# A change to a kernel

A Trainium2 kernel in raw Bass. Each change is traced through the code before it is run; then its result is given, and at the end why.

## The inputs

The reference program's inputs, by name, type and shape:

~~~text
L0_attn_x: float32 [4, 512, 512]
L0_attn_Wq: float32 [512, 512]
L0_attn_bq: float32 [512]
L0_attn_Wk: float32 [512, 512]
L0_attn_bk: float32 [512]
L0_attn_Wv: float32 [512, 512]
L0_attn_bv: float32 [512]
L0_attn_Wo: float32 [512, 512]
L0_attn_bo: float32 [512]
L0_ffn_W_base: float32 [512, 512]
L0_ffn_b_base: float32 [512]
L0_ffn_lora_A: float32 [16, 8, 512]
L0_ffn_lora_B: float32 [16, 512, 8]
L0_ffn_router_W: float32 [16, 512]
L0_ffn_router_b: float32 [16]
L0_ffn_domain_prior: float32 [16]
L0_ffn_active: int32 [4]
L0_c: float32 [4, 512]
L0_wmod: float32 [512, 3072]
~~~

## The kernel

This version passes the check below. Parts that the changes do not touch are left out, as marked.

~~~python
import concourse.bass as bass
from concourse import mybir
from concourse.alu_op_type import AluOpType as ALU
from contextlib import ExitStack
F32 = mybir.dt.float32
F32R = mybir.dt.float32r
BF16 = mybir.dt.bfloat16
I32 = mybir.dt.int32
ACT = mybir.ActivationFunctionType
AX_X = mybir.AxisListType.X
B, L, D, H = 4, 512, 512, 32
HD = D // H
KT = D // 128
QB = L // 128
FT = KT
NU = B * FT
SLOTS = 12
VW = HD + 1
E_TOT, E_ACT, RANK = 16, 4, 8
EZ = RANK + 1
ZR = E_ACT * RANK
NEG = -3.0e38
EPS = 1e-5
# ... lines 24 to 42 left out
def aux_plan(ft, last):
    fills, slots, ends = [], [[] for _ in range(SLOTS)], []
    for kinds, first, final in aux_fills(ft, last):
# ... lines 46 to 48 left out
        while high - low > 1:
            level = (low + high) // 2
            fits = sum(max(0, level - c) for c in SLOT_COST[first:final + 1]) >= whole
            low, high = (low, level) if fits else (level, high)
        k, room = first, max(0, high - SLOT_COST[first])
        for f, n, c in products:
            while room < c // 2 and k < final:
# ... lines 56 to 62 left out
def fill_base(o, last):
# ... lines 64 to 66 left out
    return FILLS_0 + FILLS_B * (o // FT) + sum(units[:o % FT])
FILLS_B = 20
PRE_FILLS = 2
FILLS_0 = 8
ALL_FILLS = fill_base(FT - 1, True) + FILLS_B * (B - 1) + 2
def at(b, per_batch, offset):
    return b * per_batch + offset
def adaln_block_kernel(nc, x, WqT, WkT, WvT, bqkv_cols, WoT, bo, WbT, b_base, loraAT, loraBT, bias_prior, active,
                       cT, wmod, out):
    ao_dram = nc.dram_tensor("ao_dram", [B * L, D], F32, kind="Internal").ap()
    ar_dram = nc.dram_tensor("ar_dram", [D, ZR + E_ACT], F32, kind="Internal").ap()
    br_dram = nc.dram_tensor("br_dram", [ZR, D], F32, kind="Internal").ap()
    rp_dram = nc.dram_tensor("rp_dram", [1, 2 * E_ACT], F32, kind="Internal").ap()
    x_rows = x.rearrange("b t c -> (b t) c")
    gate_dram = nc.dram_tensor("gate_dram", [2, D // 128, 32, 128], F32, kind="Internal").ap()
    ctx = ExitStack()
    with ctx:
        def sb(name, shape, dt=F32, stack=ctx):
            return stack.enter_context(nc.sbuf_tensor(name, shape, dt))
        def sem(name):
            return ctx.enter_context(nc.semaphore(name))
        ident = sb("ident", [128, 128])
        modT = sb("modT", [128, 4, KT, B])
        bcol = sb("bcol", [128, 3, KT])
# ... lines 91 to 97 stand in the diff
            WK = [sb(f"WK{i}", [128, KT, D], F32R, pa) for i in range(2)]
            WV = [sb(f"WV{i}", [128, KT, D], F32R, pa) for i in range(2)]
            HT = [sb(f"HT{i}", [128, KT, L], F32R, pa) for i in range(2)]
            QS = sb("QS", [128, FT, 4, L], F32R, pa)
            KS = sb("KS", [128, FT, 4, L], F32R, pa)
            PR = sb("PR", [128, 2, 4, P_LEN], F32, pa)
            V = sb("V", [128, QB, H, VW], F32, pa)
            XH = sb("XH", [128, QB, D], F32, pa)
            QE = sb("QE", [128, 2, L], F32R, pa)
            KE = sb("KE", [128, 2, L], F32R, pa)
            HF = sb("HF", [128, 2, L], F32, pa)
            OE = sb("OE", [128, L], F32, pa)
            AO = sb("AO", [128, 2, QB, 128], F32, pa)
            tri = sb("tri", [128, L], BF16, pa)
            MB = sb("MB", [128, 2, 2 * QB, 2], F32, pa)
            NM = sb("NM", [128, 2 * QB, 2, 2], F32R, pa)
            MT = sb("MT", [8, L], F32R, pa)
# ... lines 115 to 121 left out
        X1 = sb("X1", [128, 2, QB, D], F32, pbs)
        AT = [sb(f"AT{i}", [128, KT, L], F32R, pbs) for i in range(2)]
        HF2 = sb("HF2", [128, 2, L], F32, pbs)
        T1 = sb("T1", [128, 2, D], F32, pbs)
        XH2 = sb("XH2", [128, QB, D], F32, pbs)
        H2 = [[sb(f"H2_{n}_{i}", [128, KT, L], F32R, pbs) for i in range(2)] for n in range(2)]
        ZST = sb("ZST", [98, L], F32R, pbs)
        ZTs = sb("ZTs", [128, L], F32, pbs)
# ... lines 130 to 134 left out
        AL = sb("AL", [128, 4, QB, E_ACT], F32, pbs)
# ... lines 136 to 139 left out
        ARW = sb("ARW", [128, KT, ZR + E_ACT], F32, pbs)
        BO = sb("BO", [128, D], F32, pbs)
        G1 = sb("G1", [128, 2, 128], F32, pbs)
        RPB = sb("RPB", [128, E_ACT, 2], F32, pbs)
# ... lines 144 to 164 left out
        s_st, s_ag, s_eps, s_rstd, s_xh = (sem(n) for n in ("s_st", "s_ag", "s_eps", "s_rstd", "s_xh"))
        s_mx = [sem(f"s_mx{h}") for h in range(2)]
        s_mxf = [sem(f"s_mxf{h}") for h in range(2)]
        s_st_ = [sem(f"s_st_{h}") for h in range(2)]
# ... lines 169 to 172 left out
        s_pj = sem("s_pj")
# ... lines 174 to 182 left out
        s_tb, s_bh, s_bl, s_z2 = sem("s_tb"), sem("s_bh"), sem("s_bl"), sem("s_z2")
        s_bf = [sem("s_bf0"), sem("s_bf1")]
        s_w, s_t1, s_x1, s_st2, s_ag2, s_ep2, s_rs2, s_xh2 = (sem(n) for n in (
            "s_w", "s_t1", "s_x1", "s_st2", "s_ag2", "s_ep2", "s_rs2", "s_xh2"))
        s_gbo, s_xb, s_f, s_t2, s_y = (sem(n) for n in ("s_gbo", "s_xb", "s_f", "s_t2", "s_y"))
# ... lines 188 to 194 left out
        def wait_apart(eng, sems, count):
            if not isinstance(count, int):
# ... lines 197 to 212 left out
        def pe_score_fill(pe, b, o, k):
# ... lines 214 to 216 left out
            for h in range(2):
                pe.wait_ge(s_ex[h], at(b, 48, 12 * o + k))
                for i, off in [[(0, 0)], [(1, 0), (3, 384)], [(2, 0)]][s]:
                    n = L - 128 * i
                    mm = nc.tensor.matmul(ST[h][:, off:off + n], KS[rows(h, 50), f, j, i * 128:(i + 1) * 128],
                                          QS[rows(h, 50), f, j, 128 * i:L], start=True, stop=True)
                mm.then_inc(s_st_[h], 1)
        def pe_max_transpose(pe, b, e):
            pe.wait_ge(s_nm, at(b, 8, e + 1))
            if not (isinstance(b, int) and 8 * b + e < 1):
# ... lines 227 to 232 left out
        def pe_pv(pe, b, g, blocks):
            f, gi = (g // 2) % 4, g % 2
            if 0 in blocks:
# ... lines 236 to 238 left out
                for n in range(2):
                    pe.wait_ge(s_pjf[n], at(b, 10, 10 * bb + FILLS_0 // 2 + (0 if f < 2 else 4)))
            for i in blocks:
                for h4 in range(4):
                    head = 8 * f + 4 * (h4 // 2) + 2 * gi + h4 % 2
                    mm = nc.tensor.matmul(PO[32 * h4:32 * h4 + VW, 128 * i:L], V[:, i, head, :],
                                          PR[:, gi, h4, BLK_OFF[i]:BLK_OFF[i] + L - 128 * i],
# ... lines 246 to 248 left out
        def pe_out_transpose(pe, b, g):
            pe.wait_ge(s_oe, at(b, 8, g + 1))
            pe.wait_ge(s_mtd, min(b * 8 + g + 3, 2 * NU) if isinstance(b, int) else at(b, 8, g + 3))
# ... lines 252 to 255 left out
        def pe_aux_products(pe, b, kind, arg, fill, products):
            dst = PJ[fill % 2]
            n_all = COST[kind][0]
            for n in products:
                if n == 0:
                    pe.wait_ge(s_pjf[fill % 2], at(b, 10, fill // 2))
                if kind in "qk":
                    W = WQ if kind == "q" else WK
                    kt, (wi, hi) = n // 3, [(0, 0), (0, 1), (1, 0)][n % 3]
                    mm = nc.tensor.matmul(dst[:, :], W[wi][:, kt, arg * 128:(arg + 1) * 128], HT[hi][:, kt, :],
# ... lines 266 to 272 left out
                elif kind == "x":
                    mm = nc.tensor.transpose(dst[:, n * 128:(n + 1) * 128], XH[:, n, arg * 128:(arg + 1) * 128],
                                             ident[:, :])
                else:
                    kt, c = n // 4, n % 4
                    col = (arg % 2) * D + 128 * c
                    mm = nc.tensor.matmul(dst[32 * c:32 * c + B, 0:128], silu_c[:, 3, kt, :], wm_late[:, kt, col:col + 128],
                                          start=(kt == 0), stop=(kt == KT - 1))
                if n == n_all - 1:
                    mm.then_inc(s_pj, 1)
# ... lines 283 to 296 left out
        def pe_slot(pe, b, o, k, last=False):
            final = last and o == 3
            if o < 0:
                pe_aux(pe, b, o, k, last)
            if not final:
# ... lines 302 to 306 left out
            if k == 7 and not final:
                pe_max_transpose(pe, b, 2 * o + 2)
            first = isinstance(b, int) and 4 * b + o <= 0
# ... lines 310 to 319 left out
            if final and k in FINAL:
                pe_step(pe, FINAL[k])
        def act_q(act, b, kind, o, fill):
            E, bi, s_hi, s_prev = (QE, 0, s_qhi, s_q) if kind == "q" else (KE, 1, s_khi, s_k)
            f = o % 4
            act.wait_ge(s_pj, at(b, FILLS_B, fill + 1))
            if not (isinstance(b, int) and 4 * b + o == 0):
# ... lines 327 to 329 left out
        def act_v(act, b, vh, tt, fill):
            act.wait_ge(s_pj, at(b, FILLS_B, fill + 1))
# ... lines 332 to 334 left out
        def act_x(act, b, up, kt, fill):
            act.wait_ge(s_pj, at(b, FILLS_B, fill + 1))
            nc.scalar.activation(HT[0][:, kt, :], PJ[fill % 2][:, :], ACT.Identity,
                                 scale=mod_col(1, kt, b, up), bias=mod_col(0, kt, b, up)).then_inc(s_hh, 1)
        def mod_col(which, kt, b, up):
            bb = b + up
            return modT[:, which, kt, bb:bb + 1] if isinstance(bb, int) else modT[:, which, kt, bass.ds(bb, 1)]
        def act_m(act, b, arg, fill):
            act.wait_ge(s_pj, at(b, FILLS_B, fill + 1))
# ... lines 344 to 348 left out
        def act_exp(act, b, o, k):
# ... lines 350 to 353 left out
            for h in range(2):
                act.wait_ge(s_st_[h], at(b, 48, 12 * o + k + 1))
# ... lines 356 to 361 left out
        def ended(o, k, last):
            o, k = (o, k - 1) if k else (o - 1, SLOTS - 1)
# ... lines 364 to 368 left out
        def act_slot(act, b, o, k, last=False):
            final = last and o == 3
            first = isinstance(b, int) and 4 * b + o <= 0
# ... lines 372 to 377 left out
            if k == 7 and not final:
# ... lines 379 to 383 left out
            if final and k in FINAL:
                act_step(act, FINAL[k])
# ... lines 386 to 399 left out
        def dve_max(dve, b, o, k):
            jj, s = (k // 3) % 2, k % 3
            for h in range(2):
                wait_apart(dve, [s_mx[h]], at(b, 48, 12 * o + k + 1))
                for qb, off in [[(3, 0)], [(2, 0), (0, 384)], [(1, 0)]][s]:
                    n = (qb + 1) * 128
                    last = nc.vector.tensor_tensor_reduce(
                        out=MX[h][:, off:off + n], in0=MX[h][:, off:off + n], in1=tri[:, L - n:L], scale=1.0, scalar=NEG,
                        op0=ALU.add, op1=ALU.max, accum_out=MB[:, k // 6, 2 * qb + h, jj:jj + 1])
                last.then_inc(s_mxf[h], 1)
        def dve_neg_max(dve, b, e):
# ... lines 411 to 413 left out
            nc.vector.tensor_scalar(NM[:, :, 0, :], MB[:, e % 2, :, :], -1.0, None, ALU.mult).then_inc(s_nmh, 1)
            dve.wait_ge(s_nmh, at(b, 8, e + 1))
            nc.vector.scalar_tensor_tensor(NM[:, :, 1, :], MB[:, e % 2, :, :], -1.0, NM[:, :, 0, :].bitcast(F32), ALU.mult,
                                           ALU.subtract).then_inc(s_nm, 1)
        def dve_out(dve, b, g):
# ... lines 419 to 427 left out
            nc.vector.tensor_tensor(dst, view[:, :, :, 0:HD], RD[:, :, :].unsqueeze(3).to_broadcast([128, 2 * QB, 2, HD]),
                                    ALU.mult).then_inc(s_od, 1)
        def dve_aux(dve, b, kind, arg, fill, oo):
            if kind in "qk":
# ... lines 432 to 434 left out
                nc.vector.scalar_tensor_tensor(E[:, 1, :], PJ[fill % 2][:, :], bcol[:, bi, o % 4:o % 4 + 1],
                                               E[:, 0, :].bitcast(F32), ALU.add, ALU.subtract)\
                    .then_inc(s_pjf[fill % 2], 1)
            elif kind == "x":
# ... lines 439 to 441 left out
                dve.wait_ge(s_hl, at(b, 4, n - 1))
                nc.vector.tensor_scalar(HF[:, arg % 2, :], PJ[fill % 2][:, :], mod_col(1, arg, b, up), mod_col(0, arg, b, up),
                                        ALU.mult, ALU.add).then_inc(s_pjf[fill % 2], 1)
        def dve_stats(dve, b, n, tt):
            if tt == 0:
                dve.wait_ge(s_xl, at(b, 16, 16 * n + 16))
                if not (isinstance(b, int) and b + n == 0):
                    dve.wait_ge(s_xh, at(b, 4, 4 * n))
            nc.vector.bn_stats(lnw[:, tt, :], XH[:, tt, :]).then_inc(s_st, 1)
        def dve_aggregate(dve, b, n):
            wait_apart(dve, [s_st], at(b, 4, 4 * n + 4))
# ... lines 453 to 462 stand in the diff
            final = last and o == 3
            if not final:
                dve_max(dve, b, o + 1, k)
            if k % 6 == 5 and not final:
                dve_neg_max(dve, b, 2 * (o + 1) + k // 6)
            if k == 5 and not first:
                dve_out(dve, b, 2 * o - 1)
            if k == 11 and o >= 0:
                dve_out(dve, b, 2 * o)
            for kind, arg, fill, oo in ended(o, k, last):
                dve_aux(dve, b, kind, arg, fill, oo)
            if final and k in FINAL and k < 9:
                dve_step(dve, FINAL[k])
            if final and k >= 10:
# ... lines 477 to 489 stand in the diff
            for i in range(QB):
                part = PR[:, gi, jj::2, BLK_OFF[i]:BLK_OFF[i] + 128]
# ... lines 492 to 500 stand in the diff
                nc.gpsimd.tensor_tensor(HT[1][:, arg, :], HF[:, arg % 2, :], HT[0][:, arg, :].bitcast(F32), ALU.subtract)\
                    .then_inc(s_hl, 1)
        def pool_slot(pool, b, o, k, last=False):
            final = last and o == 3
            if last and o == 2 and k == 0:
                pool_losel(pool)
            for kind, arg, fill, oo in ended(o, k, last):
# ... lines 508 to 519 stand in the diff
                pool.wait_ge(s_lh, part + 1)
                nc.gpsimd.tensor_tensor((WO, WB)[w][1][:, kt, :], raw_late[:, w, kt, :],
                                        (WO, WB)[w][0][:, kt, :].bitcast(F32), ALU.subtract).then_inc(s_ll, 1)
        def sp_heads(sp, b, kind, o, fill):
            E, S, s_rows, parts = (QE, QS, s_q, (0, 1, 0)) if kind == "q" else (KE, KS, s_k, (0, 0, 1))
            f = o % 4
            sp.wait_ge(s_pjf[fill % 2], at(b, 10, fill // 2 + 1))
            for r, part in enumerate(parts):
                for h in range(2):
                    sp.dma_start(S[64 * h + 16 * r:64 * h + 16 * r + 16, f, :, :].rearrange("p j t -> p (j t)")
                                 .bitcast(F32), E[64 * h:64 * h + 64, part, :].bitcast(F32)).then_inc(s_rows[f], 16)
        def sp_max_rows(sp, b, e):
# ... lines 532 to 534 left out
                sp.dma_start(QS[64 * h + SHIFT_ROWS:64 * h + SHIFT_ROWS + 2, f, 2 * gi:2 * gi + 2, :]
                             .rearrange("p j t -> p (j t)").bitcast(F32), MT[4 * h:4 * h + 4, :].bitcast(F32)).then_inc(s_mrow[gi], 16)
        def sp_store_ao(sp, b, o):
            f, bb = o % 4, b + o // 4
            sp.wait_ge(s_od, at(b, 8, 2 * o + 3))
            rows_ = ao_dram[bass.ds(bb * L, L), :] if not isinstance(bb, int) else ao_dram[bb * L:(bb + 1) * L, :]
            sp.dma_start(rows_.rearrange("(q p) c -> p q c", p=128)[:, :, f * 128:(f + 1) * 128],
                         AO[:, f % 2, :, :]).then_inc(s_ao[f % 2], 16)
        def sp_load_x(sp, b, n):
            bb = b + n
            rows_ = x[bb, :, :] if isinstance(bb, int) else x[bass.ds(bb, 1), :, :].rearrange("a t c -> (a t) c")
            sp.dma_start(XH[:, :, :], rows_.rearrange("(q p) c -> p q c", p=128)).then_inc(s_xl, 16)
# ... lines 547 to 555 stand in the diff
                sp_max_rows(sp, b, 2 * o + 2)
            for kind, arg, fill, oo in ended(o, k, last):
                if kind in "qk":
# ... lines 559 to 566 stand in the diff
                    .then_inc(s_wml, 16)
                for w, src in enumerate((WoT, WbT)):
                    sp.dma_start(raw_late[:, w, :, :], src.rearrange("(t p) c -> p t c", p=128)).then_inc(s_rawl, 16)
            if last and o == 2 and k == 2:
                sp_load_lora(sp)
                for h in range(2):
                    sp.wait_ge(s_st_[h], 12 * (NU - 2))
                sp_load_attention(sp, 0)
                sp_load_attention(sp, 1)
            if last and o == 2 and k == 10:
                sp.wait_ge(s_pj, fill_base(3, True) + FILLS_B * b)
                sp.dma_start(wm_late[:, :, :], wmod[:, 4 * D:6 * D].rearrange("(t p) c -> p t c", p=128))\
                    .then_inc(s_wml, 16)
            if final and k == 0:
                sp_store_gate(sp, 0)
                sp_load_gate(sp, 0, 0)
                sp_load_gate(sp, 0, 1)
                for h in range(2):
                    sp.wait_ge(s_st_[h], 12 * (NU - 1))
                for tt in range(QB):
                    sp_load_residual(sp, 0, tt)
            if final and k == 10:
                sp_store_gate(sp, 1)
                sp_load_gate(sp, 1, 0)
                sp_load_gate(sp, 1, 1)
        def phase_a(eng, slot):
            for n in range(-SLOTS, 6):
                slot(eng, 0, n // SLOTS, n % SLOTS)
            with eng.Fori(0, B - 1) as b:
                for n in range(6, 4 * SLOTS + 6):
                    slot(eng, b, n // SLOTS, n % SLOTS)
            for n in range(6, 4 * SLOTS):
                slot(eng, B - 1, n // SLOTS, n % SLOTS, last=True)
        SLICES = [(WQ, 0, 128), (WK, 0, 128), (WQ, 128, D), (WK, 128, D), (WV, 0, D)]
        raw_of = {id(W): r for W, r in zip((WQ, WK, WV), raw_w)}
        XB = [*MX, *ST]
        FINAL = {2 + kt: ("T", 0, kt) for kt in range(KT)} | {9: ("W", 0, 0), 10: ("W", 0, 1)}
        STEPS = [("W", 0, 3), ("M", 0)] + [("T", 1, kt) for kt in range(KT)] + [("L", 0), ("W", 1, 0)] + \
            [("X", 0, kt) for kt in range(KT)]
        for n in range(B):
            w = [[("W", n + 1, tt)] for tt in range(QB)] if n + 1 < B else [[], [("F", n, 0)], [("F", n, 1)], []]
            if n == 0:
                w[0] = []
            tiles = [("T", n + 2, kt) for kt in range(KT)] if n + 2 < B else []
            tiles += [("X", n + 1, kt) for kt in range(KT)] if n + 1 < B else []
            t = [tiles[a:c] for a, c in ([(0, 2), (2, 4), (4, 6), (6, 8)] if n + 2 < B else [(0, 0), (0, 1), (1, 3), (3, 4)])]
            STEPS += w[0] + [("ZT", n)] + w[1] + [("ZN", n)] + w[2] + w[3]
            STEPS += ([("F", n, 0)] if n + 1 < B else []) + [("ZS", n)] + t[0] + ([("F", n, 1)] if n + 1 < B else [])
            STEPS += [("FL", n, 0), ("FL", n, 1)] + t[1]
            STEPS += [("F", n, 2), ("FL", n, 2)] + t[2] + [("F", n, 3), ("FL", n, 3)] + t[3]
        TILES = [s for s in [*FINAL.values(), *STEPS] if s[0] in "TX"]
        TB, YW, YF, ZB, ZN = bank[0:2], bank[6:8], bank[4:6], bank[2], bank[3]
        def tile_of(kind, n, kt):
            return TILES.index((kind, n, kt))
        def pe_tile(pe, kind, n, kt):
            src = AON[:, n % 2, :, :] if kind == "T" else XH2
            if (kind, n, kt) == ("T", 0, 0):
                for h in range(2):
                    pe.wait_ge(s_mxf[h], 12 * NU)
            if kind == "T":
                pe.wait_ge(s_ald[n % 2], 16 * (n // 2 + 1))
            else:
                pe.wait_ge(s_xh2, QB * (n + 1))
            i = tile_of(kind, n, kt)
# ... lines 631 to 634 left out
            mm.then_inc(s_tb, 1)
# ... lines 636 to 643 left out
        def pe_phase_b(pe):
            for step in STEPS:
                pe_step(pe, step)
        def pe_step(pe, step):
            kind, n = step[0], step[1]
            if kind == "M":
                for h in range(2):
                    pe.wait_ge(s_ex[h], 12 * NU)
# ... lines 652 to 654 left out
            if kind in "TX":
                pe_tile(pe, kind, n, step[2])
            if kind == "W":
                tt = step[2]
# ... lines 659 to 662 left out
                else:
                    pe.wait_ge(s_t1, i - 1)
                pe_products(pe, YW[i % 2], AT, WO, tt, lambda kt: pe.wait_ge(s_bl, tile_of("T", n, kt) + 1), True)\
                    .then_inc(s_w, 1)
            if kind == "ZT":
# ... lines 668 to 670 left out
                for kt in range(KT):
                    pe.wait_ge(s_bl, tile_of("X", n, kt) + 1)
# ... lines 673 to 676 left out
            if kind == "F":
                i = QB * n + step[2]
                if i == 0:
                    pe.wait_ge(s_oe, 2 * NU)
                    pe.wait_ge(s_od, 2 * NU + 1)
                pe.wait_ge(s_t2, i - 1 if i > 1 else 0)
                pe_products(pe, YF[i % 2], H2[n % 2], WB, step[2], None, False)
            if kind == "FL":
                i = QB * n + step[2]
# ... lines 686 to 688 left out
                nc.tensor.matmul(YF[i % 2][:, :], ZST[:, step[2] * 128:(step[2] + 1) * 128], BT[:, :], start=False,
# ... lines 690 to 703 left out
        def act_tile(act, kind, n, kt):
            i = tile_of(kind, n, kt)
            act.wait_ge(s_tb, i + 1)
# ... lines 707 to 712 left out
        def act_phase_b(act):
            for step in STEPS:
                act_step(act, step)
        def act_step(act, step):
            kind, n = step[0], step[1]
            if kind in "TX":
                if step == ("X", 0, 0):
                    act.wait_ge(s_z2, 3)
                act_tile(act, kind, n, step[2])
# ... lines 722 to 732 left out
        def dve_tile(dve, kind, n, kt):
            i = tile_of(kind, n, kt)
            dve.wait_ge(s_bh, i + 1)
            dve.wait_ge(s_bl, i - 1 if i > 1 else 0)
            if kind == "T":
                op = nc.vector.tensor_scalar(HF2[:, i % 2, :], TB[i % 2][:, :], bcol[:, 2, kt:kt + 1], None, ALU.add)
            else:
                op = nc.vector.tensor_scalar(HF2[:, i % 2, :], TB[i % 2][:, :], modT[:, 3, kt, n:n + 1],
                                             modT[:, 2, kt, n:n + 1], ALU.mult, ALU.add)
            op.then_inc(s_bf[i % 2], 1)
        def dve_gate(dve, g):
# ... lines 744 to 747 left out
            nc.vector.tensor_scalar(G1[:, 0, :], MOD[:, row, :], 0.0, 2.0, ALU.is_ge, ALU.mult).then_inc(s_gate, 1)
            nc.vector.scalar_tensor_tensor(G1[:, 1, :], MOD[:, row, :], -1.0, MOD[:, row, :], ALU.mult, ALU.max)\
                .then_inc(s_gate, 1)
            dve.wait_ge(s_gate, 4 * g + 2)
            nc.vector.tensor_scalar(G1[:, 0, :], G1[:, 0, :], 1.0, None, ALU.subtract).then_inc(s_gate, 1)
            dve.wait_ge(s_gate, 4 * g + 3)
            nc.vector.scalar_tensor_tensor(MOD[:, row, :], G1[:, 1, :], 0.25, G1[:, 0, :], ALU.max, ALU.mult)\
                .then_inc(s_gate, 1)
        chain = [0]
        def dve_phase_b(dve):
            for step in STEPS:
                dve_step(dve, step)
        def dve_step(dve, step):
            def link(ins):
                chain[0] += 1
# ... lines 763 to 768 stand in the diff
                    nc.vector.tensor_scalar(modT[:, 2 + c, :, :], ZN[:, c * 128:(c + 1) * 128].rearrange(
                        "p (t w) -> p t w", w=32)[:, :, 0:B], float(c), None, ALU.add).then_inc(s_z2, 1)
            if kind == "L":
                dve.wait_ge(s_pv, 2 * NU + 1)
                nc.vector.memset(ZS[:, :, 96:98].bitcast(F32), 1.0)
                for w in range(2):
                    nc.vector.memset(ART[w][:, :, :].bitcast(F32), 0.0)
                dve.wait_ge(s_lw, 7 * 16)
                nc.vector.tensor_scalar(RPB[:, :, 1], RPB[:, :, 1], 1e-12, None, ALU.add)
                link(nc.vector.tensor_copy(BT[:, :], BR[:, :]))
                nc.vector.tensor_copy(ART[0][:, :, 0:36], ARW[:, :, :]).then_inc(s_lset, 1)
                dve.wait_ge(s_pc, 4)
                nc.vector.scalar_tensor_tensor(BT[:, :], BT[:, :].bitcast(F32), losel[0:98, :], BR[:, :], ALU.mult,
                                               ALU.add).then_inc(s_btd, 1)
                dve.wait_ge(s_lset, 1)
                nc.vector.tensor_tensor(ART[1][:, :, 0:36], ARW[:, :, :], ART[0][:, :, 0:36].bitcast(F32),
                                        ALU.subtract).then_inc(s_lset, 1)
            if kind in "TX":
                dve_tile(dve, kind, n, step[2])
            if kind == "W":
                tt = step[2]
                i = QB * n + tt
                if tt == 0:
                    dve.wait_ge(s_ga[n % 2], 16 * (n // 2 + 1))
# ... lines 793 to 811 stand in the diff
                    return ap.unsqueeze(1).to_broadcast([128, QB, E_ACT])
                def over_experts(ap):
                    return ap.unsqueeze(2).to_broadcast([128, QB, E_ACT])
                dve.wait_ge(s_zn, n + 1)
                link(nc.vector.tensor_tensor(AL[:, 0, :, :], zn[:, :, :, RANK], over_tiles(RPB[:, :, 0]), ALU.add))
                link(nc.vector.reduce_max(AR1[:, 0, :], AL[:, 0, :, :], AX_X))
                nc.vector.tensor_tensor(AL[:, 1, :, :], AL[:, 0, :, :], over_experts(AR1[:, 0, :]), ALU.subtract)\
                    .then_inc(s_lg, 1)
                dve.wait_ge(s_ex2, n + 1)
                link(nc.vector.tensor_tensor(AL[:, 0, :, :], AL[:, 2, :, :], over_tiles(RPB[:, :, 1]), ALU.mult))
                link(nc.vector.reduce_sum(AR1[:, 1, :], AL[:, 0, :, :], AX_X))
                link(nc.vector.reciprocal(AR1[:, 2, :], AR1[:, 1, :]))
                link(nc.vector.scalar_tensor_tensor(AL[:, 3, :, :], AL[:, 0, :, :], 2.0, over_experts(AR1[:, 2, :]),
                                                    ALU.mult, ALU.mult))
                if n:
                    dve.wait_ge(s_zsp, n)
                link(nc.vector.tensor_tensor(
                    ZF[:, :, :].rearrange("p t (e r) -> p t e r", r=RANK),
                    zn[:, :, :, 0:RANK],
                    AL[:, 3, :, :].unsqueeze(3).to_broadcast([128, QB, E_ACT, RANK]), ALU.mult))
                link(nc.vector.tensor_copy(ZS[:, :, 0:ZR], ZF[:, :, :]))
                nc.vector.tensor_copy(ZS[:, :, ZR:2 * ZR], ZF[:, :, :])
                nc.vector.tensor_tensor(ZS[:, :, 2 * ZR:3 * ZR], ZF[:, :, :], ZS[:, :, 0:ZR].bitcast(F32),
                                        ALU.subtract).then_inc(s_zs, 1)
            if kind == "FL":
                tt = step[2]
                i = QB * n + tt
                if tt == 0:
                    dve.wait_ge(s_gb[n % 2], 16 * (n // 2 + 1))
                dve.wait_ge(s_f, i + 1)
                dve.wait_ge(s_out[i % 2], 16 * (i // 2))
                nc.vector.tensor_tensor(T2[:, i % 2, :], YF[i % 2][:, :], GT[:, n % 2, 1, :], ALU.mult)\
                    .then_inc(s_t2, 1)
# ... lines 845 to 859 stand in the diff
            pool.wait_ge(s_bf[i % 2], i // 2 + 1)
            nc.gpsimd.tensor_tensor(dst[1][:, kt, :], HF2[:, i % 2, :], dst[0][:, kt, :].bitcast(F32), ALU.subtract)\
                .then_inc(s_bl, 1)
        def pool_phase_b(pool):
            for step in STEPS:
                pool_step(pool, step)
        def pool_step(pool, step):
            kind, n = step[0], step[1]
# ... lines 868 to 878 stand in the diff
            for n, (op, fill, base, mult) in enumerate([(ALU.is_ge, 0.0, -ZR, 1), (ALU.is_ge, 0.0, 2 * ZR - 1, -1),
                                                        (ALU.not_equal, -1.0, -3 * ZR - 1, 1)]):
                pool.wait_ge(s_pc, n + 1)
                nc.gpsimd.affine_select(out=losel[:, :], in_=losel[:, :], compare_op=op, fill=fill, base=base,
                                        pattern=[[0, 1]], channel_multiplier=mult).then_inc(s_pc, 1)
        def pool_residual(pool, n, tt):
            if tt == 0:
                if n == 0:
                    pool.wait_ge(s_bol, 16)
                pool.wait_ge(s_xb, QB * n)
                pool.wait_ge(s_ga[n % 2], 16 * (n // 2 + 1))
                nc.gpsimd.tensor_tensor(GBO[:, :], BO[:, :], GT[:, n % 2, 0, :], ALU.mult).then_inc(s_gbo, 1)
            pool.wait_ge(s_gbo, n + 1)
            pool.wait_ge(s_x1l[n % 2][tt], 16 * (n // 2 + 1))
            nc.gpsimd.tensor_tensor(X1[:, n % 2, tt, :], X1[:, n % 2, tt, :], GBO[:, :], ALU.add).then_inc(s_xb, 1)
        def sp_gather_expert(sp, e):
            sp.wait_ge(s_ix, 3)
            ex = sp.value_load(idx[0:1, 0, e:e + 1], min_val=0, max_val=E_TOT - 1)
            sp.dma_start(ar_dram[:, e * EZ:(e + 1) * EZ],
                         loraAT[:, bass.ds(ex, 1), :].rearrange("c a r -> c (a r)")).then_inc(s_gath, 16)
            sp.dma_start(br_dram[e * RANK:(e + 1) * RANK, :],
                         loraBT[bass.ds(ex, 1), :, :].rearrange("a r c -> (a r) c")).then_inc(s_gath, 16)
            sp.dma_start(rp_dram[:, 2 * e:2 * e + 2], bias_prior[bass.ds(ex, 1), :]).then_inc(s_gath, 16)
        def sp_load_attention(sp, n):
            for par in range(2):
                sp.wait_ge(s_ao[par], 16 * 2 * (n + 1))
            sp.dma_start(AON[:, n % 2, :, :], ao_dram[n * L:(n + 1) * L, :].rearrange("(q p) c -> p q c", p=128))\
                .then_inc(s_ald[n % 2], 16)
        def sp_load_residual(sp, n, tt):
            rows_ = (n * QB + tt) * 128
            sp.dma_start(X1[:, n % 2, tt, :], x_rows[rows_:rows_ + 128, :]).then_inc(s_x1l[n % 2][tt], 16)
# ... lines 910 to 913 left out
        def sp_load_gate(sp, g, n):
            sp.dma_start(GT[:, n % 2, g, :].rearrange("p (c j) -> p c j", j=128),
                         gate_dram[g, :, n, :].unsqueeze(0).to_broadcast([128, D // 128, 128]))\
                .then_inc((s_ga, s_gb)[g][n % 2], 16)
        def sp_load_lora(sp):
            sp.wait_ge(s_pj, FILLS_0 + FILLS_B * (B - 1))
            sp.wait_ge(s_gath, 16 * 3 * E_ACT)
            sp.dma_start(BO[:, :], bo.to_broadcast([128, D])).then_inc(s_bol, 16)
            sp.dma_start(ARW[:, :, :], ar_dram.rearrange("(t p) c -> p t c", p=128)).then_inc(s_lw, 16)
            for r in range(3):
                sp.dma_start(BR[r * ZR:(r + 1) * ZR, :], br_dram).then_inc(s_lw, 16)
            for r in range(2):
                sp.dma_start(BR[3 * ZR + r:3 * ZR + r + 1, :], b_base).then_inc(s_lw, 16)
            sp.dma_start(RPB[:, :, :].rearrange("p e a -> p (e a)"), rp_dram.to_broadcast([128, 2 * E_ACT])).then_inc(s_lw, 16)
        def sp_phase_b(sp):
            for step in STEPS:
                kind, n = step[0], step[1]
                if kind == "T" and step[2] == KT - 1 and n + 1 < B:
                    sp.wait_ge(s_tb, tile_of("T", n - 1, KT - 1) + 1)
                    sp_load_attention(sp, n + 1)
                if kind == "FL":
                    tt = step[2]
                    i = QB * n + tt
                    sp.wait_ge(s_y, i + 1)
                    sp.dma_start(out[i * 128:(i + 1) * 128, :], T2[:, i % 2, :]).then_inc(s_out[i % 2], 16)
# ... lines 939 to 945 stand in the diff
            for par in range(2):
                sp.wait_ge(s_out[par], 16 * B * QB // 2)
        @block.tensor
        def _(pe):
            pe.sem_inc(s_pv, 1)
            pe.wait_ge(s_id, 2)
            pe.wait_ge(s_xh, QB)
            for kt in range(KT):
                for tt in range(QB):
                    mm = nc.tensor.transpose(XB[kt][:, tt * 128:(tt + 1) * 128], XH[:, tt, kt * 128:(kt + 1) * 128],
                                             ident[:, :])
                mm.then_inc(s_x0, 1)
# ... lines 958 to 960 left out
            for kt in range(KT):
                for c in range(4):
                    mm = nc.tensor.matmul(PO[32 * c:32 * c + B, 0:256], silu_c[:, 3, kt, :],
# ... lines 964 to 978 left out
            last_group = 2 * NU - 1
            pe_step(pe, ("W", 0, 2))
            pe_pv(pe, B - 1, last_group - 8 * (B - 1), range(QB))
            pe_out_transpose(pe, B - 1, last_group - 8 * (B - 1))
            pe_phase_b(pe)
        @block.scalar
        def _(act):
            act.wait_ge(s_c, 16)
            nc.scalar.activation(silu_c[:, 1, :, :], silu_c[:, 0, :, :], ACT.Exp, scale=-1.0).then_inc(s_e, 1)
            def act_part(n):
                W, lo, hi = SLICES[n]
                act.wait_ge(s_raw[n], 16)
                nc.scalar.activation(W[0][:, :, lo:hi], raw_of[id(W)][:, :, lo:hi], ACT.Copy).then_inc(s_whi, 1)
# ... lines 992 to 1006 left out
            for kind, arg, fill, oo in ended(4, 0, True):
                act_aux(act, B - 1, kind, arg, fill, oo)
            act_out(act, B - 1, 2 * NU - 1 - 8 * (B - 1))
            act_phase_b(act)
        @block.vector
        def _(dve):
            dve.wait_ge(s_e, 1)
            nc.vector.tensor_scalar(silu_c[:, 1, :, :], silu_c[:, 1, :, :], 1.0, None, ALU.add).then_inc(s_d1, 1)
# ... lines 1015 to 1017 left out
            nc.vector.tensor_tensor(silu_c[:, 3, :, :], silu_c[:, 0, :, :], silu_c[:, 2, :, :], ALU.mult).then_inc(s_sc, 1)
            dve.wait_ge(s_idx, 16)
            nc.vector.tensor_scalar(idx[:, 1, :], idx[:, 0, :], 0, E_TOT, ALU.is_lt, ALU.mult).then_inc(s_ix, 1)
            dve.wait_ge(s_ix, 1)
            nc.vector.tensor_tensor(idx[:, 2, :], idx[:, 0, :], idx[:, 1, :], ALU.add).then_inc(s_ix, 1)
# ... lines 1023 to 1025 left out
            for tt in range(QB):
                dve_stats(dve, 0, 0, tt)
            dve_aggregate(dve, 0, 0)
            for tt in range(QB):
                dve_xhat(dve, 0, 0, tt)
            def dve_part(n):
                W, lo, hi = SLICES[n]
                dve.wait_ge(s_whi, n + 1)
                nc.vector.tensor_tensor(W[1][:, :, lo:hi], raw_of[id(W)][:, :, lo:hi], W[0][:, :, lo:hi].bitcast(F32),
                                        ALU.subtract).then_inc(s_wlo, 1)
# ... lines 1036 to 1039 left out
            nc.vector.tensor_copy(modT[:, 0, :, :].rearrange("p (c n) b -> p c n b", n=2), mod_cols[:, 0:2, :, 0:B])\
                .then_inc(s_pt0, 1)
            nc.vector.tensor_scalar(modT[:, 1, :, :].rearrange("p (c n) b -> p c n b", n=2), mod_cols[:, 2:4, :, 0:B], 1.0,
                                    None, ALU.add).then_inc(s_pt0, 1)
            dve.wait_ge(s_pt0, 5)
            dve.wait_ge(s_ones, 32)
            for kt in range(KT):
                dve.wait_ge(s_hh, kt + 1)
                if kt > 1:
                    dve.wait_ge(s_hl, kt - 1)
                nc.vector.tensor_scalar(HF[:, kt % 2, :], XB[kt][:, :], mod_col(1, kt, 0, 0), mod_col(0, kt, 0, 0),
                                        ALU.mult, ALU.add).then_inc(s_hf0, 1)
            for fill, kind in enumerate("qk"):
                dve_part(fill + 2)
                dve_aux(dve, 0, kind, 0, fill, -2)
            dve_part(4)
            dve.wait_ge(s_init, 1)
            phase_a(dve, dve_slot)
            dve_step(dve, ("W", 0, 2))
            dve_out(dve, B - 1, 2 * NU - 1 - 8 * (B - 1))
# ... lines 1060 to 1072 stand in the diff
                                    base=0, pattern=[[-1, 128]], channel_multiplier=1)
            nc.gpsimd.memset(V[:, :, :, HD:VW], 1.0).then_inc(s_init, 1)
            for kt in range(KT):
                pool.wait_ge(s_hf0, kt + 1)
                nc.gpsimd.tensor_tensor(HT[1][:, kt, :], HF[:, kt % 2, :], HT[0][:, kt, :].bitcast(F32), ALU.subtract)\
                    .then_inc(s_hl, 1)
            phase_a(pool, pool_slot)
            pool_step(pool, ("W", 0, 2))
            pool_phase_b(pool)
        @block.sync
        def _(sp):
            sp.dma_start(silu_c[:, 0, :, :], cT.rearrange("(t p) b -> p t b", p=128)).then_inc(s_c, 16)
            sp.dma_start(idx[:, 0, :], active).then_inc(s_idx, 16)
            sp_load_x(sp, 0, 0)
            sources = {id(WQ): WqT, id(WK): WkT, id(WV): WvT}
            def sp_weights(n):
                W, lo, hi = SLICES[n]
                sp.dma_start(raw_of[id(W)][:, :, lo:hi],
                             sources[id(W)].rearrange("(t p) c -> p t c", p=128)[:, :, lo:hi]).then_inc(s_raw[n], 16)
# ... lines 1092 to 1098 left out
            for h in range(2):
                sp.dma_start(KS[64 * h + SHIFT_ROWS:64 * h + SHIFT_ROWS + 2, :, :, :].rearrange("p f j t -> p (f j) t")
                             .bitcast(F32), HF[0:2, 0, :].unsqueeze(1).to_broadcast([2, 4 * FT, L])).then_inc(s_ones, 16)
# ... lines 1102 to 1104 left out
            for h in range(2):
                sp.wait_ge(s_st_[h], 12 * NU)
            for tt in range(QB):
                sp_load_residual(sp, 1, tt)
            sp_store_ao(sp, B - 1, 3)
            sp_phase_b(sp)
def kernel(L0_attn_x, L0_attn_Wq, L0_attn_bq, L0_attn_Wk, L0_attn_bk, L0_attn_Wv, L0_attn_bv, L0_attn_Wo, L0_attn_bo,
# ... lines 1112 to 1126 left out
    arrays = dict(
# ... lines 1128 to 1131 left out
        loraBT=n["Bm"].transpose(0, 2, 1), bias_prior=np.stack([n["rb"], n["prior"]], axis=1), active=n["act"].reshape(1, E_ACT),
# ... lines 1133 to 1139 left out
    args.append(nc.dram_tensor("out_0", [B * L, D], F32, kind="ExternalOutput").ap())
    adaln_block_kernel(nc, *args)
    r = run_bass_kernel_spmd(nc, [ins], core_ids=[0])
    return r.results[0]["out_0"].reshape(B, L, D)
~~~

## The check

Each version is built for the chip and then run in the instruction-level simulator with its race detector on. The run must end, and the outputs must be finite and agree with the reference within bounds. A version can fail by a data race, a semaphore race, a deadlock, NaN or inf, wrong values, a read of memory that it has not written, or a refusal by the build. The simulator fills memory that was never written with NaN and refuses most reads of bytes that still belong to an earlier tile. The race detector takes semaphore waits and drains, with what follows from them, as order. Queue order serves between TensorE's matmuls and transposes, except in the row-tile case below; on another engine it does not order a compute instruction's write after an earlier compute instruction's read, whatever the distance. It also counts as data races, when nothing orders them, two engines on one PSUM bank and 32-partition quadrant, reads included; two matmuls from different row tiles of one tiling mode into one bank and quadrant; and two Pool instructions in which different Q7 cores both read or both write the same 16 partitions, the cores being counted from each operand's start partition. A wait on an engine's compute instruction covers its earlier compute instructions. Most reads of SBUF or PSUM bytes last written under another tensor's name are refused, padding included.

## Change 1, to the kernel above

~~~diff
--- before.py
+++ after.py
@@ -91,7 +91,7 @@
         silu_c = sb("silu_c", [128, 4, KT, B])
         lnw = sb("lnw", [128, QB, 6])
         lnm = sb("lnm", [128, QB, 2])
-        lns = sb("lns", [128, 3, QB])
+        veps, rstd, neg_half = sb("veps", [128, QB]), sb("rstd", [128, QB]), sb("neg_half", [128, QB])
         idx = sb("idx", [1, 3, E_ACT], I32)
         with ExitStack() as pa:
             WQ = [sb(f"WQ{i}", [128, KT, D], F32R, pa) for i in range(2)]
@@ -453,10 +453,10 @@
             for tt in range(QB):
                 nc.vector.bn_aggr(lnm[:, tt, :], lnw[:, tt, :]).then_inc(s_ag, 1)
             dve.wait_ge(s_ag, at(b, 4, 4 * n + 4))
-            nc.vector.tensor_scalar(lns[:, 0, :], lnm[:, :, 1], EPS, None, ALU.add).then_inc(s_eps, 1)
+            nc.vector.tensor_scalar(veps[:, :], lnm[:, :, 1], EPS, None, ALU.add).then_inc(s_eps, 1)
         def dve_xhat(dve, b, n, tt):
             dve.wait_ge(s_rstd, at(b, 1, n + 1))
-            nc.vector.tensor_scalar(XH[:, tt, :], XH[:, tt, :], lnm[:, tt, 0:1], lns[:, 1, tt:tt + 1], ALU.subtract,
+            nc.vector.tensor_scalar(XH[:, tt, :], XH[:, tt, :], lnm[:, tt, 0:1], rstd[:, tt:tt + 1], ALU.subtract,
                                     ALU.mult).then_inc(s_xh, 1)
         def dve_slot(dve, b, o, k, last=False):
             first = isinstance(b, int) and 4 * b + o <= 0
@@ -477,13 +477,14 @@
                 dve_step(dve, FINAL[k - 1])
             if final and k in (0, 9):
                 dve_gate(dve, k // 9)
-            n = SLOTS * o + k - 12
-            if 0 <= n < QB and not last:
-                dve_stats(dve, b, 1, n)
-            if n == QB and not last:
-                dve_aggregate(dve, b, 1)
-            if QB < n <= 2 * QB and not last:
-                dve_xhat(dve, b, 1, n - QB - 1)
+            if o == 1 and not last:
+                if k < 3:
+                    for tt in ([0], [1], [2, 3])[k]:
+                        dve_stats(dve, b, 1, tt)
+                if k == 3:
+                    dve_aggregate(dve, b, 1)
+                if 4 <= k < 4 + QB:
+                    dve_xhat(dve, b, 1, k - 4)
         def pool_mask(pool, b, o, k):
             gi, jj = k // 6, (k // 3) % 2
             wait_apart(pool, s_ex, at(b, 48, 12 * o + k + 1))
@@ -492,9 +493,9 @@
                 last = nc.gpsimd.affine_select(out=part, in_=part, compare_op=ALU.is_ge, fill=0.0, base=0,
                                                pattern=[[0, 2], [1, 128]], channel_multiplier=-1)
             last.then_inc(s_mask, 1)
-        def pool_norm(pool, b, n):
+        def pool_rstd(pool, b, n):
             pool.wait_ge(s_eps, at(b, 1, n + 1))
-            nc.gpsimd.tensor_tensor(lns[:, 1, :], lns[:, 0, :], lns[:, 2, :], ALU.pow).then_inc(s_rstd, 1)
+            nc.gpsimd.tensor_tensor(rstd[:, :], veps[:, :], neg_half[:, :], ALU.pow).then_inc(s_rstd, 1)
         def pool_aux(pool, b, kind, arg, fill, oo):
             if kind == "x":
                 pool.wait_ge(s_pjf[fill % 2], at(b, 10, fill // 2 + 1))
@@ -508,12 +509,14 @@
                 pool_aux(pool, b, kind, arg, fill, oo)
             if k % 3 == 2 and o >= 0:
                 pool_mask(pool, b, o, k)
-            if o == 1 and k == QB and not last:
-                pool_norm(pool, b, 1)
             if final and k in FINAL and k < 9:
                 pool_step(pool, FINAL[k])
-            if final and k >= 10:
-                pool_step(pool, FINAL[k - 1])
+            if final and k == 8:
+                pool_residual(pool, 0, 0)
+            if final and k in (9, 10):
+                pool_step(pool, FINAL[k])
+            if o == 1 and k == 3 and not last:
+                pool_rstd(pool, b, 1)
             part = SLOTS * (o - 2) + k - 5
             if last and 0 <= part < 8:
                 w, kt = part // 4, part % 4
@@ -547,9 +550,6 @@
         def sp_slot(sp, b, o, k, last=False):
             final = last and o == 3
             first = isinstance(b, int) and 4 * b + o <= 0
-            if (o, k) == (0, 6) and not last:
-                sp.wait_ge(s_pj, at(b, FILLS_B, FILLS_0 - 6))
-                sp_load_x(sp, b, 1)
             if k == 1 and o >= 0:
                 sp_max_rows(sp, b, 2 * o + 1)
             if k == 7 and not final:
@@ -559,8 +559,11 @@
                     sp_heads(sp, b, kind, oo + 2, fill)
             if k == 5 and not first:
                 sp_store_ao(sp, b, o - 1)
-            if isinstance(b, int) and b == 0 and o == 0 and k < E_ACT:
-                sp_gather_expert(sp, k)
+            if (o, k) == (0, 8) and not last:
+                sp.wait_ge(s_pj, at(b, FILLS_B, FILLS_0 - 6))
+                sp_load_x(sp, b, 1)
+            if last and o == 1 and 0 <= k - 6 < E_ACT:
+                sp_gather_expert(sp, k - 6)
             if last and o == 1 and k == 10:
                 sp.wait_ge(s_pj, fill_base(2, True) + FILLS_B * b)
                 sp.dma_start(wm_late[:, :, :], wmod[:, 2 * D:4 * D].rearrange("(t p) c -> p t c", p=128))\
@@ -763,6 +766,26 @@
                 ins.then_inc(s_ch, 1)
                 dve.wait_ge(s_ch, chain[0])
             kind, n = step[0], step[1]
+            def ln_stats(i):
+                dve.wait_ge(s_x1, i + 1)
+                nc.vector.bn_stats(lnw[:, i % QB, :], X1[:, i // QB % 2, i % QB, :]).then_inc(s_st2, 1)
+            def ln_aggregate(i):
+                dve.wait_ge(s_st2, i + 1)
+                nc.vector.bn_aggr(lnm[:, i % QB, :], lnw[:, i % QB, :]).then_inc(s_ag2, 1)
+            def ln_eps(i):
+                t = i % QB
+                dve.wait_ge(s_ag2, i + 1)
+                nc.vector.tensor_scalar(veps[:, t:t + 1], lnm[:, t, 1:2], EPS, None, ALU.add).then_inc(s_ep2, 1)
+            def ln_normalise(i):
+                n, t = i // QB, i % QB
+                dve.wait_ge(s_rs2, i + 1)
+                if i == 0:
+                    for h in range(2):
+                        dve.wait_ge(s_st_[h], 12 * NU)
+                if t == 0 and n:
+                    dve.wait_ge(s_tb, tile_of("X", n - 1, KT - 1) + 1)
+                nc.vector.tensor_scalar(XH2[:, t, :], X1[:, n % 2, t, :], lnm[:, t, 0:1], rstd[:, t:t + 1],
+                                        ALU.subtract, ALU.mult).then_inc(s_xh2, 1)
             if kind == "M":
                 dve.wait_ge(s_z2, 1)
                 for c in range(2):
@@ -793,19 +816,26 @@
                 dve.wait_ge(s_w, i + 1)
                 nc.vector.tensor_tensor(T1[:, i % 2, :], YW[i % 2][:, :], GT[:, n % 2, 0, :], ALU.mult)\
                     .then_inc(s_t1, 1)
+                if tt:
+                    ln_stats(i - 1)
                 dve.wait_ge(s_t1, i + 1)
                 dve.wait_ge(s_xb, i + 1)
                 nc.vector.tensor_tensor(X1[:, n % 2, tt, :], T1[:, i % 2, :], X1[:, n % 2, tt, :], ALU.add)\
                     .then_inc(s_x1, 1)
-                dve.wait_ge(s_x1, i + 1)
-                nc.vector.bn_stats(lnw[:, tt, :], X1[:, n % 2, tt, :]).then_inc(s_st2, 1)
-                dve.wait_ge(s_st2, i + 1)
-                nc.vector.bn_aggr(lnm[:, tt, :], lnw[:, tt, :]).then_inc(s_ag2, 1)
-                dve.wait_ge(s_ag2, i + 1)
-                nc.vector.tensor_scalar(lns[:, 0, tt:tt + 1], lnm[:, tt, 1:2], EPS, None, ALU.add).then_inc(s_ep2, 1)
-                if tt % 2 or tt == QB - 1:
-                    for t in (tt - 1, tt):
-                        dve_normalise(dve, n, t)
+                if tt:
+                    ln_aggregate(i - 1)
+                if tt == QB - 1:
+                    ln_stats(i)
+                if tt:
+                    ln_eps(i - 1)
+                if tt == QB - 1:
+                    ln_aggregate(i)
+                    ln_eps(i)
+                if tt > 1:
+                    ln_normalise(i - 2)
+                if tt == QB - 1:
+                    ln_normalise(i - 1)
+                    ln_normalise(i)
             if kind == "ZN":
                 zn = ZN[:, 0:QB * 36].rearrange("p (t e z) -> p t e z", e=E_ACT, z=EZ)
                 def over_tiles(ap):
@@ -845,15 +875,6 @@
                 dve.wait_ge(s_t2, i + 1)
                 nc.vector.tensor_tensor(T2[:, i % 2, :], T2[:, i % 2, :], X1[:, n % 2, tt, :], ALU.add)\
                     .then_inc(s_y, 1)
-        def dve_normalise(dve, n, t):
-            dve.wait_ge(s_rs2, QB * n + t + 1)
-            if (n, t) == (0, 0):
-                for h in range(2):
-                    dve.wait_ge(s_st_[h], 12 * NU)
-            if t == 0 and n:
-                dve.wait_ge(s_tb, tile_of("X", n - 1, KT - 1) + 1)
-            nc.vector.tensor_scalar(XH2[:, t, :], X1[:, n % 2, t, :], lnm[:, t, 0:1], lns[:, 1, t:t + 1], ALU.subtract,
-                                    ALU.mult).then_inc(s_xh2, 1)
         def pool_tile(pool, kind, n, kt):
             dst = AT if kind == "T" else H2[n % 2]
             i = tile_of(kind, n, kt)
@@ -868,11 +889,13 @@
             if kind in "TX":
                 pool_tile(pool, kind, n, step[2])
             if kind == "W":
-                i, tt = QB * n + step[2], step[2]
-                pool_residual(pool, n, tt)
-                pool.wait_ge(s_ep2, i + 1)
-                nc.gpsimd.tensor_tensor(lns[:, 1, tt:tt + 1], lns[:, 0, tt:tt + 1], lns[:, 2, tt:tt + 1], ALU.pow)\
-                    .then_inc(s_rs2, 1)
+                i = QB * n + step[2] + 1
+                if i < B * QB:
+                    pool_residual(pool, i // QB, i % QB)
+                for t in [step[2] - 1] * (step[2] > 0) + [QB - 1] * (step[2] == QB - 1):
+                    pool.wait_ge(s_ep2, QB * n + t + 1)
+                    nc.gpsimd.tensor_tensor(rstd[:, t:t + 1], veps[:, t:t + 1], neg_half[:, t:t + 1], ALU.pow)\
+                        .then_inc(s_rs2, 1)
         def pool_losel(pool):
             pool.wait_ge(s_pj, FILLS_0 + FILLS_B * (B - 1))
             nc.gpsimd.memset(losel[:, :], -1.0).then_inc(s_pc, 1)
@@ -939,7 +962,7 @@
                     if n + 2 < B:
                         sp_load_residual(sp, n + 2, tt)
                         if tt == 0:
-                            sp.wait_ge(s_xb, QB * (n + 1))
+                            sp.wait_ge(s_t1, QB * (n + 1))
                             sp_load_gate(sp, 0, n + 2)
                         if tt == QB - 1:
                             sp_load_gate(sp, 1, n + 2)
@@ -1060,13 +1083,13 @@
             dve_phase_b(dve)
         @block.gpsimd
         def _(pool):
-            nc.gpsimd.memset(lns[:, 2, :], -0.5)
+            nc.gpsimd.memset(neg_half[:, :], -0.5)
             nc.gpsimd.memset(HF[:, 0, :], 1.0).then_inc(s_one, 1)
             nc.gpsimd.memset(ident[:, :], 0.0).then_inc(s_id, 1)
             pool.wait_ge(s_id, 1)
             nc.gpsimd.affine_select(out=ident[:, :], in_=ident[:, :], compare_op=ALU.not_equal, fill=1.0, base=0,
                                     pattern=[[-1, 128]], channel_multiplier=1).then_inc(s_id, 1)
-            pool_norm(pool, 0, 0)
+            pool_rstd(pool, 0, 0)
             nc.gpsimd.memset(tri[:, :], 0.0).then_inc(s_id, 1)
             pool.wait_ge(s_id, 3)
             nc.gpsimd.affine_select(out=tri[:, L - 128:L], in_=tri[:, L - 128:L], compare_op=ALU.is_ge, fill=NEG,
~~~

### Trace

1. Hunks in order.
 - Buffers: `lns` [128,3,QB] becomes `veps`, `rstd`, `neg_half`, each [128,QB].
 - Phase A layer norm: `dve_aggregate` writes `veps` and `dve_xhat` reads `rstd`. In slot o=1, stats run at k 0..2 (two at k=2), the aggregate at 3, xhat at 4..7.
 - Pool: `pool_norm` becomes `pool_rstd` at o=1, k=3. `pool_residual(pool, 0, 0)` is added at final k=8, and FINAL[9], FINAL[10] run at k=9, 10.
 - SP: `sp_load_x` moves from (0,6) to (0,8). The expert gathers move to the last batch, o=1, k 6..9.
 - DVE phase B: the layer norm of a tile is staggered behind later "W" steps by `ln_stats`, `ln_aggregate`, `ln_eps`, `ln_normalise`; `dve_normalise` is removed.
 - Pool "W": the residual of tile i+1 now runs first, then the reciprocal roots of tile tt-1 (and of tile 3 at tt=3).
 - SP "FL": the reload of gate 0 waits on `s_t1` instead of `s_xb`.
 - Pool start: the memset of -0.5 goes to `neg_half`.

2. New names: who writes first? `nc.gpsimd.memset(neg_half[:, :], -0.5)` is the first Pool instruction, and Pool waits on `s_id` follow it before `pool_rstd(pool, 0, 0)`. `veps` is written whole in `dve_aggregate` before `s_eps`, and `rstd` whole in `pool_rstd` before `s_rstd`. All operands are SBUF, so GpSimd may use them; the Trainium skill's PSUM page bars it from PSUM only. Nothing is read unwritten.

3. Phase A: can the shifted slots form a cycle or overwrite XH early? The load of XH still follows `sp.wait_ge(s_pj, at(b, FILLS_B, FILLS_0 - 6))`, and `dve_stats` at tt=0 still waits `s_xl` at 16n+16. At k=3 DVE runs all four aggregates and `s_eps`; Pool waits `s_eps` in that same slot. DVE's first need of `s_rstd` is k=4. No wait points backwards there. `lnw` reuse is covered because the aggregate's `s_ag` wait precedes `veps`. This place holds.

4. Gathers: `sp_gather_expert` runs at last, o=1, k=6..9. `sp_load_lora` waits `s_gath` at 16·3·E_ACT = 192 at last, o=2, k=2, later on the same SP queue. The order still serves.

5. SP gate reload, `sp.wait_ge(s_t1, QB * (n + 1))`. GT[:, n%2, 0, :] has two readers: the DVE T1 multiply, covered by `s_t1`, and Pool's GBO multiply. Is the Pool read still ordered? SP has already passed `s_y` of FL(n,0). DVE issued that add after its "W" steps of n, each with `dve.wait_ge(s_xb, i + 1)`, and `s_xb` follows the GBO multiply on Pool. The Pool read is covered through DVE.

6. Pool "W" for batch 0, by hand. Final k=8 does residual(0,0). W(0,0) does residual(0,1) and no root. W(0,1) does residual(0,2) and root 0. W(0,2) does residual(0,3) and root 1. W(0,3) has i=4, so residual(1,0), which needs `s_xb` at 4 (met), `s_ga[1]` at 16 (gate 0 of batch 1, loaded at final k=0) and `s_x1l[1][0]` at 16. SP issues that last load after `s_st_` reaches 12·NU, ahead of `sp_phase_b`. Then roots 2 and 3 follow. DVE W(0,3) runs `ln_normalise(1)`, `(2)`, `(3)`, needing `s_rs2` 2, 3, 4. Batch 0 runs through.

7. Middle trip, batch 1. The step list for n=0 gives, with `w[0] = []`: ZT(0), W(1,1), ZN(0), W(1,2), W(1,3), F(0,0), ZS(0), tiles, F(0,1), FL(0,0), FL(0,1) and so on; W(1,0) stood earlier. So W(1,3) comes before FL(0,0) for every engine that walks STEPS.
 Pool at W(1,3): i = 4·1+3+1 = 8 < 16, so it calls `pool_residual(pool, 2, 0)`. The waits there include:
 - `s_xb` at 8: met by residual(1,3), done in W(1,2).
 - `pool.wait_ge(s_ga[n % 2], 16 * (n // 2 + 1))`: `s_ga[0]` at 32.
 - `s_x1l[0][0]` at 32.
 Are the second loads issued yet?

8. Who raises them? `s_ga[0]` gets 16 from the batch 0 load at final k=0, and its next 16 from `sp_load_gate(sp, 0, n + 2)` with n=0, which stands in SP's FL(0,0). `s_x1l[0][0]` gets its second 16 from `sp_load_residual(sp, n + 2, tt)`, in that same FL(0,0). Both lie behind `sp.wait_ge(s_y, i + 1)` with i=0, so SP needs `s_y` at 1.

9. Who raises `s_y`? DVE does, in its FL(0,0) branch, by the T2 add with `.then_inc(s_y, 1)`. DVE must first get through W(1,3), where i=7 and tt=3. There it does `ln_normalise(5)`, needing `s_rs2` at 6, then `ln_normalise(6)`, needing 7, then `ln_normalise(7)`, needing 8.
 Pool's count of roots before W(1,3): four from batch 0, tile 0 in W(1,1) and tile 1 in W(1,2), six in all. So `ln_normalise(5)` passes and `ln_normalise(6)` needs the seventh root.

10. Is the seventh root issued before Pool's residual wait? In the new code, `pool_residual(pool, i // QB, i % QB)` precedes `for t in [step[2] - 1] * (step[2] > 0) + [QB - 1] * (step[2] == QB - 1)`. For step[2]=3 that loop makes t=2 and t=3, the seventh and eighth roots, both behind the blocked residual on the one Pool queue. The Trainium skill's PSUM page calls the GpSimd queue strict FIFO, so the roots cannot pass the waiting instruction.
 The cycle is closed: Pool waits for the `s_ga[0]` reload, SP waits for `s_y` 1, DVE waits for `s_rs2` 7, Pool holds root 7.

11. Could the lines left out break it? Only another increment of `s_rs2`, `s_y`, `s_ga[0]` or `s_x1l[0][0]` could. The printed producers account for every count that batches 0 and 1 need, and an extra increment would upset the thresholds. The old code ran residual(2,0) only in W(2,0), which stands in the steps of n=1, after FL(0,0), so the reload was already due. The hoist by one tile crosses that border only at tt=3 with a batch n+1 ≥ 2; batch 1 was preloaded, which is why step 6 passes.

12. Remaining places, briefly. `rstd` columns are rewritten by Pool after `s_ep2`, which covers DVE's earlier reads. `veps` columns are rewritten by DVE after `s_rs2` from batch 1 on, and for batch 0 after `s_rstd`. `lnm` rewrites for batch n+1 follow X tiles of batch n that needed `s_xh2`, and DVE's tile waits carry that order. `GBO` is rewritten only after `s_xb` at QB·n. No race appears in these.

13. Weighing: the cycle of steps 7 to 10 uses only semaphore counts and queue order, so it arises on every schedule, at W(1,3) in phase B. No earlier fault was found in phase A or batch 0. The forecast is a hang with Pool, DVE and SP waiting on each other, and TensorE and ScalarE stalled behind them.

Verdict before the run: it deadlocks (chance of passing: 3 in 100).

### Result

The version deadlocked.

~~~text
DeadlockException: Deadlock detected!
simulate(): machine quiescent with 22 timeline(s) still parked — deadlock:
  core 0 I-2590: parked on SemWait { wait: SyncWait { sync_type: semaphore, id: 191, ant_name: Some("s_bf0"), wait_mode: sem_ge_imm, wait_value: Some(7), wait_reg: None }, receive_overhead_ns: 29 }
  core 0 I-4027: parked on SemWait { wait: SyncWait { sync_type: semaphore, id: 187, ant_name: Some("s_tb"), wait_mode: sem_ge_imm, wait_value: Some(15), wait_reg: None }, receive_overhead_ns: 8 }
[cut]
~~~

## Trying a fix

Steps 7 to 10 found it. `s_tb` at 15 is ScalarE's wait for tile 14, T(2,2). `s_bf0` at 7 counts DVE's tile 12, unissued behind W(1,3); its waiter is likely TensorE reusing `TB[0]`. The message is cut. Roots 7 and 8 must precede `pool_residual(2,0)`.

~~~diff
--- before.py
+++ after.py
@@ -890,11 +890,11 @@
                 pool_tile(pool, kind, n, step[2])
             if kind == "W":
-                i = QB * n + step[2] + 1
-                if i < B * QB:
-                    pool_residual(pool, i // QB, i % QB)
                 for t in [step[2] - 1] * (step[2] > 0) + [QB - 1] * (step[2] == QB - 1):
                     pool.wait_ge(s_ep2, QB * n + t + 1)
                     nc.gpsimd.tensor_tensor(rstd[:, t:t + 1], veps[:, t:t + 1], neg_half[:, t:t + 1], ALU.pow)\
                         .then_inc(s_rs2, 1)
+                i = QB * n + step[2] + 1
+                if i < B * QB:
+                    pool_residual(pool, i // QB, i % QB)
         def pool_losel(pool):
             pool.wait_ge(s_pj, FILLS_0 + FILLS_B * (B - 1))
~~~

DVE gets roots 7 and 8, runs tiles 12 and 13 with `s_bl` at 11 and 12 already met, and reaches FL(0,0); `s_y` then releases both reloads for Pool. W(2,3) repeats this. The new risk is a root waiting on `s_ep2` before its residual, but every DVE add needs only the residual of the previous Pool step. Left-out waits, or a race hidden behind the hang, remain the doubt. Chance of passing: 86 in 100.

The patched version passed the check.

The run confirms the order roots first, residual second; the patched version was not run on a chip. It cures the fault and keeps the early residual, but gives up making it before the step's roots, and Pool still waits in W(1,3) until SP's FL(0,0). "Every DVE add needs only the residual of the previous Pool step" is false for i = 0: residual(0,0) is called in slot k=8. The waiter named for `s_bf0` was a guess at left-out lines.

## Why change 1 failed

The deciding rule is the strict FIFO of the Pool queue, from the Trainium skill's PSUM page; the rest is code. Before the change, residual(2,0) stood in W(2,0), after FL(0,0), where SP issues both reloads, and all roots of batch 1 had been made by then. A chip would hang too (not run).

The trace in hindsight. Steps 7 to 10 decided it, and their counts hold when recounted. Step 11 set aside left-out producers by argument; the deadlock and the pass of the patched version agree with it. The printed part of the message names neither Pool's nor DVE's wait, so the ring is confirmed indirectly, by the reordering that ended it. The pass also fits step 12, which found no race in the reuse of `rstd`, `veps`, `lnm` and `GBO`, though no run tested those hunks alone.

To carry over. When a prefetch for the next batch is hoisted ahead of other work on one in-order queue, trace the load it waits for back to its issuer, and check that this issuer does not depend, directly or through other engines, on the work now queued behind the wait. Do so for each batch that reuses a buffer, starting with the first.
